# A change to a kernel

A Trainium2 kernel in raw Bass. Each change is traced through the code before it is run; then its result is given, and at the end why.

## The inputs

From the reference program:

~~~python
kernel_name = 'mk_adaln_d1_jaxref_r8_2f5bc7'
~~~

The reference program's inputs, by name, type and shape:

~~~text
L0_attn_x: float32 [16, 256, 128]
L0_attn_W_DQ: float32 [128, 32]
L0_attn_W_UQ: float32 [32, 128]
L0_attn_W_QR: float32 [32, 64]
L0_attn_W_DKV: float32 [128, 32]
L0_attn_W_UK: float32 [32, 128]
L0_attn_W_UV: float32 [32, 128]
L0_attn_W_KR: float32 [128, 4]
L0_attn_W_O: float32 [128, 128]
L0_ffn_norm_weight: float32 [128]
L0_ffn_router_weight: float32 [8, 128]
L0_ffn_gate_up_weight: float32 [8, 704, 128]
L0_ffn_down_weight: float32 [8, 128, 352]
L0_ffn_residual_alpha: float32 []
L0_c: float32 [16, 128]
L0_wmod: float32 [128, 768]
~~~

## The kernel

This version passes the check below. Parts that the changes do not touch are left out, as marked.

~~~python
import math
import numpy as np
import concourse.bass as bass
from concourse import mybir
from contextlib import ExitStack
B, S, D = 16, 256, 128
P = 128
T = S // P
H, DH, DR, DL = 16, 8, 4, 32
DQK = DH + DR
E, HID = 8, 352
HW = 3 * P
NT = B * T
NTOK = B * S
SG = 8
STATS_AFTER = {-1: 1, 0: 2, 1: 3}
LN_EPS, RMS_EPS = 1e-5, 1e-6
SCALE = 1.0 / math.sqrt(DQK)
E_HI = float(np.exp(np.float32(80.0) * np.float32(SCALE)))
E_LO = float(np.exp(np.float32(-80.0) * np.float32(SCALE)))
RG = 4
NQ = H // RG
ROWS = DH + 4 * DR
GROUP = 32
RR = H * DR + 3 * DR
STAGES = (-3, -2, -1, 0, 1, 2, 3)
VW = 32
HALF = 16
QBLK = NTOK // P + 1
QROWS = QBLK * P
DUMMY = E * QBLK
NBLK = (2 * NTOK) // P + E - 1
PAYW = D + 2
PADID = 1 << 20
C_ID, C_UT, C_ONE, C_MASK, C_TRIG = 0, 128, 256, 384, 512
C_IOTA = C_TRIG + 2 * S
C_BASE0 = C_IOTA + E
C_IDS = C_BASE0 + E
C_BLK = C_IDS + 4 * B
C_PAD = C_BLK + NBLK
CW = C_PAD + PAYW
W_DQ, W_DKV, W_UQR = 0, 128, 256
W_UKV = W_UQR + H * (DH + DR)
W_KR = W_UKV + 2 * H * DH
W_O = W_KR + 3 * DR
W_R = W_O + D
W_NW = W_R + E
W_AL = W_NW + 1
W_CT = W_AL + 1
WW = W_CT + B
F_Q, F_R = 0, 128
F_K = F_R + RR
F_V = F_K + 128
FW = F_V + 128
def adaln_kernel(nc, x, consts, wsmall, wmod, gup, down, out):
    fp32, bf16 = mybir.dt.float32, mybir.dt.bfloat16
    i32, u32 = mybir.dt.int32, mybir.dt.uint32
    ALU, ACT, AX = mybir.AluOpType, mybir.ActivationFunctionType, mybir.AxisListType
    queue = nc.dram_tensor("queue", [(DUMMY + 1) * P, PAYW], fp32).ap()
    ydram = nc.dram_tensor("ydram", [2 * NTOK, D], fp32).ap()
    qdram = nc.dram_tensor("qdram", [2, ROWS, RG, NQ, S], fp32).ap()
    kdram = nc.dram_tensor("kdram", [2, ROWS, RG, NQ, S], fp32).ap()
    modrow = nc.dram_tensor("modrow", [B, 5 * D], fp32).ap()
    ctx = ExitStack()
    with ctx:
        def sb(name, shape, dt=fp32):
            return ctx.enter_context(nc.sbuf_tensor(name, shape, dt))
        def sem(name):
            return ctx.enter_context(nc.semaphore(name))
        cst = sb("cst", [P, CW])
        ws = sb("ws", [P, WW])
        wm = sb("wm", [P, 6 * D])
        xall = sb("xall", [P, NT * D])
        gu = sb("gu", [P, E * 2 * HID])
        dn = sb("dn", [P, E * 3 * D])
        ut_bf = sb("ut_bf", [P, P], bf16)
        one_bf = sb("one_bf", [P, P], bf16)
        wf = sb("wf", [P, FW])
        st6 = sb("st6", [P, NT, 6])
        nmean1 = sb("nmean1", [P, NT])
        rstd1 = sb("rstd1", [P, NT])
        shift1 = sb("shift1", [P, NT])
        var1 = sb("var1", [P, NT])
        dm1 = sb("dm1", [P, SG])
        mhalf = sb("mhalf", [P, NT])
        epst = sb("epst", [P, 2 * T])
        scT = sb("scT", [P, B])
        saT = sb("saT", [P, B])
        ca1T = sb("ca1T", [P, B])
        mrow = sb("mrow", [B, 5 * D])
        msgn = sb("msgn", [B, D])
        mabs = sb("mabs", [B, D])
        alpha = sb("alpha", [P, 1])
        bc = sb("bc", [P, 2, 4 * D])
        xn = sb("xn", [P, T * D])
        hT = sb("hT", [P, 2, S])
        cont = sb("cont", [P, 2, 2, S])
        rope = sb("rope", [RR, 2, 2, S])
        stq = sb("stq", [P, 2, NQ, S])
        stk = sb("stk", [P, 2, NQ, S])
        va = sb("va", [P, 2, T, H * VW])
        pt = sb("pt", [P, NQ, RG, 2 * S])
        ot = sb("ot", [P, 2, S])
        rden = sb("rden", [P, T * H])
        at = sb("at", [P, T, H * DH])
        aTs = sb("aTs", [P, S])
        wog = sb("wog", [P, D])
        st2 = sb("st2", [P, T, 6])
        mv2 = sb("mv2", [P, T, 2])
        ve2 = sb("ve2", [P, T])
        rstd2 = sb("rstd2", [P, T])
        t1 = sb("t1", [P, T, D])
        h2 = sb("h2", [P, T, D])
        gbh = sb("gbh", [P, T, D])
        h2Ts = sb("h2Ts", [P, S])
        sqj = sb("sqj", [P, D])
        ss = sb("ss", [P, T])
        ve3 = sb("ve3", [P, T])
        rstd3 = sb("rstd3", [P, T])
        pl = sb("pl", [P, 2, T, 2, PAYW])
        lg = sb("lg", [P, T, E])
        mx = sb("mx", [P, T, 8])
        mi = sb("mi", [P, T, 8], u32)
        oh = sb("oh", [P, 2, T, 2, E])
        tot = sb("tot", [P, T * E], bf16)
        dif = sb("dif", [P, T])
        ex = sb("ex", [P, 2, T])
        den = sb("den", [P, T])
        base = sb("base", [P, E])
        pos = sb("pos", [P, T, E])
        pd = sb("pd", [P, T, 2, E])
        dest = sb("dest", [P, 2, T * 2], u32)
        SC = ctx.enter_context(nc.psum_tensor("SC", [P, RG, 512], fp32))
        OB, FA, FB, BK = (ctx.enter_context(nc.psum_tensor(n, [P, 512], fp32)) for n in ("OB", "FA", "FB", "BK"))
        ident = cst[:, C_ID:C_ID + P]
        names = """cst_in x_in0 x_in ws_in wm_in w_in bc_in0 bc_in1 modrow_out dummy_out
            z_va z_half bf_ready fold_done fold_ready st6_ready shift1_ready mv1_ready rstd1_ready
            sil_ready mod_done modt_ready
            mod_step mrow_ready sign_ready stat_step base_init
            xn_ready xT_done hT_ready cont_done rope_done v_done cont_ready rope_ready v_ready stq0 stq1 stk0 stk1
            sc_done exp_done clip_done pv_done o_ready ot_done rden_ready norm_done at_done ats_ready wog_ready
            wo_done x2_ready st2_ready mv2_ready ve2_ready rstd2_ready t1_ready h2_ready h2t_done h2ts_ready
            ss_ready ve3_ready rstd3_ready pl_ready gbh_ready base_ready lg_done lg_ready mx_ready mi_ready
            oh_ready tot_ready dif_ready ex_ready rank_done pos_ready bank_free pd_ready w_ready
            den_ready q_out k_out dest_ready c0_ready id_ready scat0 scat1""".split()
        s = {n: sem(n) for n in names}
        stq_in, stk_in = [s["stq0"], s["stq1"]], [s["stk0"], s["stk1"]]
        bc_in, scat = [s["bc_in0"], s["bc_in1"]], [s["scat0"], s["scat1"]]
        DMA = 16
        def need(eng, sm, value):
            if isinstance(value, int) and value <= 0:
                return
            eng.wait_ge(sm, value)
        def apart(eng):
            eng.wait_ge(s["cst_in"], DMA)
        def schedule(emit):
            for i in range(-3, B + 3):
                emit(i, *[0 <= i - behind < B for behind in STAGES])
        def batches(i):
            return [i - behind for behind in STAGES]
        def par(b):
            return b % 2
        def half(b):
            return b // 2
        def xtile(b, t=0, n=T):
            return slice((b * T + t) * D, (b * T + t + n) * D)
        def col(b):
            return slice(b, b + 1)
        NE1 = E - 1
        XBUF = 8
        UNR2 = XBUF
        M0, M1 = 2, (NBLK - 2) // UNR2
        cnt = sb("cnt", [P, E])
        cnti = sb("cnti", [P, E], i32)
        nbf = sb("nbf", [P, E])
        bend = sb("bend", [P, E])
        padi = sb("padi", [1, E], i32)
        wrow = sb("wrow", [P, E])
        ge = sb("ge", [1, NBLK, E])
        gw = sb("gw", [1, NBLK, NE1])
        bf_ = sb("bf_", [1, 3, NBLK])
        bi = sb("bi", [1, 2, NBLK], i32)
        xb = sb("xb", [P, XBUF, PAYW])
        xTs = sb("xTs", [P, 2, P])
        sg = sb("sg", [P, 2, HW])
        hidT = sb("hidT", [P, 2, HW])
        wgu = sb("wgu", [P, 2, 2, HW])
        ysb = sb("ysb", [P, XBUF, D])
        gba = stq[:, :, :, :].rearrange("p a j n -> p (a j n)").rearrange("p (b d) -> p b d", d=D)
        NCH = 8
        TCH = NT // NCH
        ybuf = [pt[:, 2 * n:2 * n + 2, :, :].rearrange("p j i c -> p (j i c)") for n in range(2)]
        GUB, XP, YP = (SC[:, 0:2, :], SC[:, 2:4, :]), (OB, FA), (FB, BK)
        names2 = """table_step table_ready pad_ready padded z_wgu wgu_ready gba_in xt_done xts_ready gu_done
            sg_ready hid_ready y_done y_ready yin0 yin1 yin2 yin3 yin4 yin5 yin6 yin7
            sum1 sum2 sum3 out_done""".split()
        s.update({n: sem(n) for n in names2})
        xb_in = [sem(f"xb_in{n}") for n in range(XBUF)]
        yscat = [sem(f"yscat{n}") for n in range(XBUF)]
        def nb_(k):
            return UNR2 * k[0] + k[1]
        def slot(k):
            return k[1] % XBUF
        def uses(k):
            return k[0] + k[1] // XBUF
        def block_steps(eng, step):
            step((0, -2), True, False, False)
            step((0, -1), True, True, False)
            step((0, 0), True, True, False)
            for n in range(1, M0 * UNR2):
                step((0, n), True, True, True)
            with eng.Fori(M0, M1) as m:
                for n in range(UNR2):
                    step((m, n), True, True, True)
            for n in range(M1 * UNR2, NBLK - 2):
                step((0, n), True, True, True)
            step((0, NBLK - 2), False, True, True)
            step((0, NBLK - 1), False, False, True)
            step((0, NBLK), False, False, True)
        REGS, LOADED = 8, 4
        def expert_registers(eng):
            experts = [eng.alloc_register(f"expert{n}") for n in range(REGS)]
            def load(k):
                n = LOADED if not isinstance(k[0], int) else min(LOADED, NBLK - nb_(k))
                if n <= 0:
                    return
                at = slice(nb_(k), nb_(k) + n) if isinstance(k[0], int) else bass.ds(k[0] * UNR2 + k[1], n)
                eng.reg_load([experts[(k[1] + c) % REGS] for c in range(n)], bi[0:1, 0, at])
            def expert(b):
                return nc.snap(experts[b[1] % REGS]).with_bounds(min_val=0, max_val=E - 1)
            return load, expert
        def plus(k, n):
            return (k[0], k[1] + n)
        block = ctx.enter_context(nc.Block())
        @block.sync
        def _(sp):
            xv = x.rearrange("b (t p) d -> p (b t) d", p=P)
            xs = xall[:, :].rearrange("p (n d) -> p n d", d=D)
            sp.dma_start(xs[:, 0:8, :], xv[:, 0:8, :]).then_inc(s["x_in0"], DMA)
            sp.dma_start(ws[:, :], wsmall).then_inc(s["ws_in"], DMA)
            sp.dma_start(wm[:, :], wmod).then_inc(s["wm_in"], DMA)
            sp.dma_start(cst[:, :], consts).then_inc(s["cst_in"], DMA)
            for n in range(1, 4):
                sp.dma_start(xs[:, 8 * n:8 * n + 8, :], xv[:, 8 * n:8 * n + 8, :]).then_inc(s["x_in"], DMA)
            sp.wait_ge(s["mrow_ready"], 1)
            sp.dma_start(modrow, mrow[:, :]).then_inc(s["modrow_out"], DMA)
            sp.wait_ge(s["cst_in"], DMA)
            sp.dma_start(queue[DUMMY * P:(DUMMY + 1) * P, :], cst[:, C_PAD:C_PAD + PAYW]).then_inc(s["dummy_out"], DMA)
            sp.wait_ge(s["modrow_out"], DMA)
            def load_bc(a):
                apart(sp)
                need(sp, s["gbh_ready"], a - 1)
                src = modrow[col(a), 0:4 * D].to_broadcast([P, 4 * D])
                sp.dma_start(bc[:, par(a), :], src).then_inc(bc_in[par(a)], DMA)
            def section(dram, f, first, rows):
                return dram[par(f)][first:first + rows].rearrange("r i j n -> (r i j) n")
            def keys_out(f):
                need(sp, s["cont_ready"], f + 1)
                need(sp, stk_in[par(f)], half(f) * (DMA * RG))
                sp.dma_start(section(kdram, f, 0, DH), cont[:, par(f), 1, :]).then_inc(s["k_out"], DMA)
                need(sp, s["rope_ready"], f + 1)
                for c in range(2):
                    rows = kdram[par(f)][DH + 2 * DR * c:DH + 2 * DR * (c + 1)].rearrange("r i j n -> r (i j) n")
                    src = rope[H * DR + DR * c:H * DR + DR * c + 2 * DR, par(f), c:c + 1, :]
                    sp.dma_start(rows, src.to_broadcast([2 * DR, H, S])).then_inc(s["k_out"], DMA)
            def queries_out(f):
                need(sp, stq_in[par(f)], half(f) * (DMA * RG))
                sp.dma_start(section(qdram, f, 0, DH), cont[:, par(f), 0, :]).then_inc(s["q_out"], DMA)
                for n in range(2):
                    rows = section(qdram, f, DH + 2 * DR * n, 2 * DR).rearrange("(c p) n -> p c n", c=2)
                    sp.dma_start(rows, rope[0:H * DR, par(f), :, :]).then_inc(s["q_out"], DMA)
            def stack(dram, dst, arrived, written, f):
                need(sp, s[written], 3 * DMA * (f + 1))
                need(sp, s["sc_done"], NQ * f - NQ)
                for i in range(RG):
                    sp.dma_start(dst[GROUP * i:GROUP * i + ROWS, par(f), :, :], dram[par(f)][:, i])\
                      .then_inc(arrived[par(f)], DMA)
            def emit(i, pre, front, vproj, attn, back, norm, route):
                g, f, v, a, r, u, q = batches(i)
                if vproj:
                    stack(kdram, stk, stk_in, "k_out", v)
                    stack(qdram, stq, stq_in, "q_out", v)
                if front:
                    keys_out(f)
                if attn:
                    load_bc(a)
                if front:
                    queries_out(f)
                if i == B - 2:
                    sp.dma_start(gu[:, :], gup).then_inc(s["w_in"], DMA)
                    sp.dma_start(dn[:, :], down).then_inc(s["w_in"], DMA)
            schedule(emit)
            sp.wait_ge(s["pad_ready"], 1)
            _, rows = nc.values_load_multi_w_load_instructions(
                padi[0:1, :], engines=[mybir.EngineType.SP], min_val=0, max_val=DUMMY * P - P)
            for row in rows:
                sp.dma_start(queue[bass.ds(row, P), :], cst[:, C_PAD:C_PAD + PAYW]).then_inc(s["padded"], DMA)
            def load(k, count, ready=lambda: None):
                first = nb_(k)
                at = slice(first, first + count) if isinstance(k[0], int) else bass.ds(k[0] * UNR2, count)
                apart(sp)
                _, rows = nc.values_load_multi_w_load_instructions(
                    bi[0:1, 1, at], engines=[mybir.EngineType.SP], min_val=0, max_val=DUMMY * P)
                ready()
                for n, row in enumerate(rows):
                    b = plus(k, n)
                    need(sp, yscat[slot(b)], uses(b) * DMA)
                    sp.dma_start(xb[:, slot(b), :], queue[bass.ds(row, P), :]).then_inc(xb_in[slot(b)], DMA)
            def queues_written():
                sp.wait_ge(scat[0], B // 2 * 4 * DMA)
                sp.wait_ge(scat[1], B // 2 * 4 * DMA)
                sp.wait_ge(s["dummy_out"], DMA)
                sp.wait_ge(s["padded"], E * DMA)
            sp.wait_ge(s["table_ready"], 1)
            load((0, 0), UNR2, queues_written)
            sp.wait_ge(s["pv_done"], 4 * B)
            gb_rows = modrow[:, 4 * D:5 * D].rearrange("(o b) d -> o b d", o=1)
            sp.dma_start(gba[:, :, :], gb_rows.to_broadcast([P, B, D])).then_inc(s["gba_in"], DMA)
            with sp.Fori(1, M1) as m:
                load((m, 0), UNR2)
            load((M1, 0), NBLK - M1 * UNR2)
            for n in range(XBUF):
                sp.wait_ge(yscat[n], (NBLK - n + XBUF - 1) // XBUF * DMA)
            yv = ydram.rearrange("(k n p) d -> p k n d", p=P, k=2)
            ov = out.rearrange("b (t p) d -> p (b t) d", p=P)
            for n in range(NCH):
                for k in range(2):
# ... lines 328 to 336 left out
        def _(pe):
# ... lines 338 to 344 left out
            def fold():
                pe.wait_ge(s["ws_in"], DMA)
                mm(FA[:, 0:F_K - 3 * DR], ws[0:DL, W_DQ:W_DQ + P], ws[0:DL, W_UQR:W_UKV], start=True, stop=True)
                mm(FB[:, 0:2 * H * DH], ws[0:DL, W_DKV:W_DKV + P], ws[0:DL, W_UKV:W_KR], start=True, stop=True)\
                    .then_inc(s["fold_done"], 1)
            fold()
            def scores(a, j):
                if j == 0:
                    need(pe, stq_in[par(a)], (half(a) + 1) * (DMA * RG))
                    need(pe, stk_in[par(a)], (half(a) + 1) * (DMA * RG))
                need(pe, s["exp_done"], NQ * a + j)
                for kt in range(T):
                    for i in range(RG):
                        at_ = slice(GROUP * i, GROUP * i + ROWS)
                        last = mm(SC[:, i, kt * S:S + kt * P], stk[at_, par(a), j, kt * P:(kt + 1) * P],
                                  stq[at_, par(a), j, kt * P:S], start=True, stop=True)
                last.then_inc(s["sc_done"], 1)
            def modulation_left():
                pe.wait_ge(s["modt_ready"], 1)
                pe.wait_ge(s["mrow_ready"], 1)
                pe.wait_ge(s["bf_ready"], 2)
            def values(a, j):
                need(pe, s["clip_done"], NQ * a + (j + 1))
# ... lines 368 to 380 left out
            def emit(i, pre, front, vproj, attn, back, norm, route):
                g, f, v, a, r, u, q = batches(i)
                if front:
                    if i == -2:
                        pe.wait_ge(s["fold_ready"], 1)
                    need(pe, s["xn_ready"], f + 1)
                    need(pe, s["cont_ready"], f)
# ... lines 388 to 395 left out
                if route:
                    need(pe, s["tot_ready"], q + 1)
                    R = FB[:, 0:3 * E]
# ... lines 399 to 517 left out
        def _(act):
# ... lines 519 to 521 left out
            def exps(a, j):
                need(act, s["sc_done"], NQ * a + (j + 1))
                need(act, s["pv_done"], NQ * a + (j - 3))
                af(pt[:, j, :, 0:S + P], SC[:, :, 0:S + P], ACT.Exp, scale=SCALE).then_inc(s["exp_done"], 1)
            def copy_out(r):
                need(act, s["pv_done"], NQ * r + NQ)
                need(act, s["ot_done"], r)
                af(ot[:, :, :].rearrange("p g n -> p (g n)"), OB[:, :], ACT.Copy).then_inc(s["o_ready"], 1)
            def normalise(g):
                groups = {0: 1, SG // T: 2, SG // T + 2: NT // SG}
                if g in groups:
                    act.wait_ge(s["shift1_ready"], groups[g])
                need(act, s["xT_done"], g)
                for t in range(T):
                    cols = slice(g * T + t, g * T + t + 1)
                    last = af(xn[:, t * D:(t + 1) * D], xall[:, xtile(g, t, 1)], ACT.Identity,
                              scale=rstd1[:, cols], bias=shift1[:, cols])
                last.then_inc(s["xn_ready"], 1)
            def emit(i, pre, front, vproj, attn, back, norm, route):
# ... lines 541 to 574 left out
                if vproj:
                    if i == -1:
                        act.wait_ge(s["z_va"], 2)
                    need(act, s["v_done"], v + 1)
                    need(act, s["pv_done"], NQ * v - NQ)
# ... lines 580 to 595 left out
                if norm:
                    need(act, s["rstd3_ready"], u + 1)
                    need(act, scat[par(u)], half(u) * (DMA * 4))
                    for t in range(T):
                        last = af(pl[:, par(u), t, :, 0:D], h2[:, t:t + 1, :].to_broadcast([P, 2, D]), ACT.Copy,
                                  scale=rstd3[:, t:t + 1])
                    last.then_inc(s["pl_ready"], 1)
# ... lines 603 to 626 left out
        def _(dve):
            V = nc.vector
            tt, ts, stt, cp = V.tensor_tensor, V.tensor_scalar, V.scalar_tensor_tensor, V.tensor_copy
            def stats(m):
                grp = slice(m * SG, (m + 1) * SG)
                for n in range(SG):
                    t = m * SG + n
                    V.bn_stats(st6[:, t, :], xall[:, t * D:(t + 1) * D]).then_inc(s["st6_ready"], 1)
                me, va_ = nmean1[:, grp], var1[:, grp]
                st = st6[:, grp, :]
                need(dve, s["st6_ready"], m * SG + SG)
                tt(me, st[:, :, 1], st[:, :, 4], ALU.add)
                tt(dm1[:, :], st[:, :, 1], st[:, :, 4], ALU.subtract)
# ... lines 640 to 645 left out
                stt(out=va_, in0=dm1[:, :], scalar=0.25, in1=va_, op0=ALU.mult, op1=ALU.add)\
                    .then_inc(s["mv1_ready"], 1)
            dve.wait_ge(s["x_in0"], DMA)
            stats(0)
# ... lines 650 to 653 left out
            dve.wait_ge(s["ws_in"], DMA)
            dve.wait_ge(s["fold_done"], 1)
            cp(wf[:, F_Q:F_K - 3 * DR], FA[:, 0:F_K - 3 * DR])
            cp(wf[:, F_K - 3 * DR:F_K], ws[:, W_KR:W_KR + 3 * DR])
            cp(wf[:, F_K:FW], FB[:, 0:2 * H * DH])
            ts(ws[:, W_R:W_R + E], ws[:, W_R:W_R + E], ws[:, W_NW:W_NW + 1], None, ALU.mult)\
                .then_inc(s["fold_ready"], 1)
            cp(ut_bf[:, :], cst[:, C_UT:C_UT + P]).then_inc(s["bf_ready"], 1)
            cp(one_bf[:, :], cst[:, C_ONE:C_ONE + P]).then_inc(s["bf_ready"], 1)
            cp(base[:, :], cst[:, C_BASE0:C_BASE0 + E]).then_inc(s["base_init"], 1)
            dve.wait_ge(s["mod_done"], 2)
# ... lines 665 to 683 left out
            def clip(a, j):
                need(dve, s["exp_done"], NQ * a + (j + 1))
                diag = pt[:, j, :, :].rearrange("p i (n c) -> p (i n) c", c=2 * P)[:, :, 0:P]
                mask = cst[:, C_MASK:C_MASK + P].rearrange("p (o c) -> p o c", o=1).to_broadcast([P, 2 * RG, P])
                stt(out=diag, in0=diag, scalar=E_LO, in1=mask, op0=ALU.max, op1=ALU.min)
                off = pt[:, j, :, P:2 * P]
                ts(off, off, E_LO, E_HI, ALU.max, ALU.min).then_inc(s["clip_done"], 1)
            def emit(i, pre, front, vproj, attn, back, norm, route):
                g, f, v, a, r, u, q = batches(i)
                if norm:
                    need(dve, s["ve2_ready"], u)
                    need(dve, s["wo_done"], u + 1)
                    tt(xall[:, xtile(u)], BK[:, S:S + T * D], xall[:, xtile(u)], ALU.add).then_inc(s["x2_ready"], 1)
                if back:
                    clip(r, 3)
                if norm:
                    need(dve, s["x2_ready"], u + 1)
                    for t in range(T):
                        last = V.bn_stats(st2[:, t, :], xall[:, xtile(u, t, 1)])
                    last.then_inc(s["st2_ready"], 1)
                    need(dve, s["st2_ready"], u + 1)
                    for t in range(T):
                        last = V.bn_aggr(mv2[:, t, :], st2[:, t, :])
                    last.then_inc(s["mv2_ready"], 1)
                if route:
                    need(dve, s["rank_done"], q + 1)
                    rank = FB[:, 0:3 * E]
                    tt(pos[:, :, :], rank[:, 0:T * E].rearrange("p (t e) -> p t e", e=E),
                       base[:, :].rearrange("p (o e) -> p o e", o=1).to_broadcast([P, T, E]), ALU.add)\
                        .then_inc(s["pos_ready"], 1)
                if norm:
                    need(dve, s["mv2_ready"], u + 1)
                    need(dve, bc_in[par(u)], (half(u) + 1) * DMA)
                    for t in range(T):
                        last = stt(out=t1[:, t, :], in0=xall[:, xtile(u, t, 1)], scalar=mv2[:, t, 0:1],
                                   in1=bc[:, par(u), D:2 * D], op0=ALU.subtract, op1=ALU.mult)
                    last.then_inc(s["t1_ready"], 1)
                if route:
                    need(dve, s["pos_ready"], q + 1)
                    tt(base[:, :], FB[:, 2 * E:3 * E], base[:, :], ALU.add).then_inc(s["bank_free"], 1)
                if attn:
                    clip(a, 0)
                if norm:
                    need(dve, s["t1_ready"], u + 1)
                    need(dve, s["rstd2_ready"], u + 1)
                    need(dve, s["pl_ready"], u)
                    need(dve, s["gbh_ready"], u)
                    for t in range(T):
                        last = stt(out=h2[:, t, :], in0=t1[:, t, :], scalar=rstd2[:, t:t + 1],
                                   in1=bc[:, par(u), 2 * D:3 * D], op0=ALU.mult, op1=ALU.add)
                    last.then_inc(s["h2_ready"], 1)
                if route:
                    need(dve, s["ex_ready"], q)
                    need(dve, s["rstd3_ready"], q + 1)
                    need(dve, s["mx_ready"], q + 1)
                    for t in range(T):
                        last = stt(out=dif[:, t:t + 1], in0=mx[:, t, 1:2], scalar=mx[:, t, 0:1],
                                   in1=rstd3[:, t:t + 1], op0=ALU.subtract, op1=ALU.mult)
                    last.then_inc(s["dif_ready"], 1)
                if front:
                    need(dve, s["rope_done"], f + 1)
                    need(dve, s["q_out"], 3 * DMA * (f - 1))
                    need(dve, s["k_out"], 3 * DMA * (f - 1))
                    tt(rope[:, par(f), :, :], FB[0:RR, 0:S].rearrange("p (o n) -> p o n", o=1).to_broadcast([RR, 2, S]),
                       cst[0:RR, C_TRIG:C_TRIG + 2 * S].rearrange("p (c n) -> p c n", c=2), ALU.mult)\
                        .then_inc(s["rope_ready"], 1)
                if route:
                    need(dve, s["oh_ready"], q + 1)
                    tt(pd[:, :, :, :], oh[:, par(q), :, :, :],
                       pos[:, :, :].rearrange("p t (o e) -> p t o e", o=1).to_broadcast([P, T, 2, E]), ALU.mult)\
                        .then_inc(s["pd_ready"], 1)
                if back:
                    need(dve, s["ot_done"], r + 1)
                    need(dve, s["at_done"], r)
                    heads = BK[:, :].rearrange("p (m w) -> p m w", w=HALF)
                    V.reciprocal(rden[:, :], heads[:, :, DH]).then_inc(s["rden_ready"], 1)
                if route:
                    need(dve, s["ex_ready"], q + 1)
                    ts(den[:, :], ex[:, par(q), :], 1.0, None, ALU.add).then_inc(s["den_ready"], 1)
                if back:
                    need(dve, s["rden_ready"], r + 1)
                    tt(at[:, :, :].rearrange("p t (m w) -> p (t m) w", w=DH), heads[:, :, 0:DH],
                       rden[:, :].rearrange("p (m o) -> p m o", o=1).to_broadcast([P, T * H, DH]), ALU.mult)\
                        .then_inc(s["norm_done"], 1)
                if route:
                    need(dve, s["pl_ready"], q + 1)
                    need(dve, s["den_ready"], q + 1)
                    V.reciprocal(pl[:, par(q), :, 0, D], den[:, :]).then_inc(s["c0_ready"], 1)
                    need(dve, s["pd_ready"], q + 1)
                    need(dve, scat[par(q)], half(q) * (DMA * 4))
                    with nc.allow_low_precision(reason="whole numbers of rows, written as integers"):
                        V.tensor_reduce(dest[:, par(q), :], pd[:, :, :, :].rearrange("p t k e -> p (t k) e"),
                                        AX.X, ALU.add).then_inc(s["dest_ready"], 1)
                    need(dve, s["c0_ready"], q + 1)
                    tt(pl[:, par(q), :, 1, D], ex[:, par(q), :], pl[:, par(q), :, 0, D], ALU.mult)\
                        .then_inc(s["w_ready"], 1)
                if attn:
                    clip(a, 1)
                    clip(a, 2)
                if norm:
                    need(dve, s["lg_done"], u + 1)
                    logits = FB[:, 0:T * E].rearrange("p (t e) -> p t e", e=E)
                    for t in range(T):
                        last = V.max(mx[:, t, :], logits[:, t, :])
                    last.then_inc(s["mx_ready"], 1)
                    need(dve, s["mx_ready"], u + 1)
                    for t in range(T):
                        last = V.max_index(mi[:, t, :], mx[:, t, :], logits[:, t, :])
                    last.then_inc(s["mi_ready"], 1)
                    need(dve, s["mi_ready"], u + 1)
                    ohr = oh[:, par(u), :, :, :]
                    tt(ohr, cst[:, C_IOTA:C_IOTA + E].rearrange("p (a o e) -> p a o e", a=1, o=1)
                       .to_broadcast([P, T, 2, E]),
                       mi[:, :, 0:2].rearrange("p t (k o) -> p t k o", o=1).to_broadcast([P, T, 2, E]), ALU.is_equal)\
                        .then_inc(s["oh_ready"], 1)
                    need(dve, s["oh_ready"], u + 1)
                    need(dve, s["rank_done"], u)
                    tt(tot[:, :].rearrange("p (t e) -> p t e", e=E), ohr[:, :, 0, :], ohr[:, :, 1, :], ALU.add)\
                        .then_inc(s["tot_ready"], 1)
                if i in STATS_AFTER:
                    dve.wait_ge(s["x_in"], 3 * DMA)
                    stats(STATS_AFTER[i])
            schedule(emit)
            V = nc.vector
            tt, ts, stt, cp = V.tensor_tensor, V.tensor_scalar, V.scalar_tensor_tensor, V.tensor_copy
            steps = [0]
            def chain(ins):
                steps[0] += 1
                ins.then_inc(s["table_step"], 1)
                dve.wait_ge(s["table_step"], steps[0])
            dve.wait_ge(s["bank_free"], B)
            cp(padi[:, :], base[0:1, :]).then_inc(s["pad_ready"], 1)
            tt(cnt[:, :], base[:, :], cst[:, C_BASE0:C_BASE0 + E], ALU.subtract)
            chain(V.memset(wrow[:, :], 1.0))
            chain(ts(cnti[:, :], cnt[:, :], float(P - 1), None, ALU.add))
            chain(ts(cnti[:, :], cnti[:, :], P.bit_length() - 1, None, ALU.arith_shift_right))
            chain(cp(nbf[:, :], cnti[:, :]))
            chain(V.tensor_tensor_scan(bend[:, :], wrow[:, :], nbf[:, :], 0.0, ALU.mult, ALU.add))
            J = cst[0:1, C_BLK:C_BLK + NBLK]
            tt(ge[:, :, :], J.rearrange("p (j o) -> p j o", o=1).to_broadcast([1, NBLK, E]),
               bend[0:1, :].rearrange("p (o e) -> p o e", o=1).to_broadcast([1, NBLK, E]), ALU.is_ge)
            chain(ts(wrow[:, :], nbf[:, :], -1.0, float(QBLK), ALU.mult, ALU.add))
            V.tensor_reduce(bf_[:, 0, :], ge[:, :, 0:NE1], AX.X, ALU.add)
            chain(tt(gw[:, :, :], ge[:, :, 0:NE1],
                     wrow[0:1, 0:NE1].rearrange("p (o e) -> p o e", o=1).to_broadcast([1, NBLK, NE1]), ALU.mult))
            chain(V.tensor_reduce(bf_[:, 1, :], gw[:, :, :], AX.X, ALU.add))
            chain(tt(bf_[:, 1, :], bf_[:, 1, :], J, ALU.add))
            chain(ts(bf_[:, 2, :], bf_[:, 1, :], -1.0, float(DUMMY), ALU.mult, ALU.add))
            chain(tt(bf_[:, 2, :], bf_[:, 2, :], ge[:, :, NE1], ALU.mult))
            chain(tt(bf_[:, 1, :], bf_[:, 1, :], bf_[:, 2, :], ALU.add))
            cp(bi[:, 0, :], bf_[:, 0, :])
            ts(bi[:, 1, :], bf_[:, 1, :], float(P), None, ALU.mult).then_inc(s["table_ready"], 1)
            def step(k, x, g, d):
                if x:
                    b = plus(k, 2)
                    need(dve, s["xt_done"], nb_(b) + 1)
                    need(dve, s["gu_done"], nb_(b) - 1)
                    cp(xTs[:, b[1] % 2, :], XP[b[1] % 2][:, 0:P]).then_inc(s["xts_ready"], 1)
                if g:
                    b = plus(k, 1)
                    need(dve, s["sg_ready"], nb_(b) + 1)
                    need(dve, s["y_done"], nb_(b) - 1)
                    tt(hidT[:, b[1] % 2, :], sg[:, b[1] % 2, :], GUB[b[1] % 2][:, 1, 0:HW], ALU.mult)\
                        .then_inc(s["hid_ready"], 1)
                if d:
                    b = plus(k, -1)
                    need(dve, s["y_done"], nb_(b) + 1)
                    need(dve, yscat[slot(b)], uses(b) * DMA)
                    ts(ysb[:, slot(b), :], YP[b[1] % 2][:, 0:D], xb[:, slot(b), D:D + 1], None, ALU.mult)\
                        .then_inc(s["y_ready"], 1)
            block_steps(dve, step)
            dve.wait_ge(s["gba_in"], DMA)
            bch = TCH // T
            for n in range(NCH):
                dve.wait_ge(s[f"yin{n}"], 2 * DMA)
                c0, c1 = n * TCH * D, (n + 1) * TCH * D
                tt(ybuf[0][:, c0:c1], ybuf[0][:, c0:c1], ybuf[1][:, c0:c1], ALU.add).then_inc(s["sum1"], 1)
                dve.wait_ge(s["sum1"], n + 1)
                for m in range(bch):
                    y = ybuf[0][:, c0 + m * T * D:c0 + (m + 1) * T * D].rearrange("p (t d) -> p t d", d=D)
                    last = tt(y, y, gba[:, n * bch + m:n * bch + m + 1, :].to_broadcast([P, T, D]), ALU.mult)
                last.then_inc(s["sum2"], 1)
        @block.gpsimd
        def _(pool):
            G = nc.gpsimd
            G.memset(epst[:, 0:T], LN_EPS)
            G.memset(epst[:, T:2 * T], RMS_EPS)
            G.memset(mhalf[:, :], -0.5).then_inc(s["z_half"], 1)
            pool.wait_ge(s["z_half"], 1)
            def finish_stats(m):
                grp = slice(m * SG, (m + 1) * SG)
                pool.wait_ge(s["mv1_ready"], m + 1)
                G.tensor_tensor(rstd1[:, grp], var1[:, grp], mhalf[:, 0:SG], ALU.pow).then_inc(s["rstd1_ready"], 1)
                pool.wait_ge(s["rstd1_ready"], m + 1)
                G.tensor_tensor(shift1[:, grp], nmean1[:, grp], rstd1[:, grp], ALU.mult)\
                    .then_inc(s["shift1_ready"], 1)
            finish_stats(0)
            pool.wait_ge(s["shift1_ready"], 1)
            G.memset(wgu[:, :, :, HID:HW], 0.0).then_inc(s["z_wgu"], 1)
            G.memset(va[:, :, :, :], 0.0).then_inc(s["z_va"], 1)
            pool.wait_ge(s["z_va"], 1)
            for hf in range(2):
                heads = va[:, :, :, hf * (H // 2) * VW:(hf + 1) * (H // 2) * VW].rearrange("p a t c -> p (a t) c")
                last = G.memset(heads.rearrange("p n (h w) -> p n h w", w=VW)[:, :, :, hf * HALF + DH], 1.0)
            last.then_inc(s["z_va"], 1)
            pool.wait_ge(s["z_va"], 2)
            def emit(i, pre, front, vproj, attn, back, norm, route):
                g, f, v, a, r, u, q = batches(i)
                if norm:
                    need(pool, s["mv2_ready"], u + 1)
                    G.tensor_tensor(ve2[:, :], mv2[:, :, 1], epst[:, 0:T], ALU.add).then_inc(s["ve2_ready"], 1)
                    need(pool, s["ve2_ready"], u + 1)
                    need(pool, s["h2_ready"], u)
                    G.tensor_tensor(rstd2[:, :], ve2[:, :], mhalf[:, 0:T], ALU.pow).then_inc(s["rstd2_ready"], 1)
                if back:
                    need(pool, bc_in[par(r)], (half(r) + 1) * DMA)
                    need(pool, s["wo_done"], r)
                    G.tensor_tensor(wog[:, :], ws[:, W_O:W_O + D], bc[:, par(r), 0:D], ALU.mult)\
                        .then_inc(s["wog_ready"], 1)
                if route:
                    need(pool, s["gbh_ready"], q + 1)
                    G.tensor_tensor(xall[:, xtile(q)], xall[:, xtile(q)], gbh[:, :, :].rearrange("p t d -> p (t d)"),
                                    ALU.add).then_inc(s["base_ready"], 1)
                    need(pool, s["pl_ready"], q + 1)
                    ids = cst[:, C_IDS + 2 * T * q:C_IDS + 2 * T * (q + 1)]
                    G.tensor_copy(pl[:, par(q), :, :, D + 1].bitcast(i32),
                                  ids.bitcast(i32).rearrange("p (t k) -> p t k", k=2)).then_inc(s["id_ready"], 1)
                if norm:
                    need(pool, s["h2_ready"], u + 1)
                    need(pool, s["base_ready"], u)
                    for t in range(T):
                        last = G.tensor_tensor(gbh[:, t, :], h2[:, t, :], bc[:, par(u), 3 * D:4 * D], ALU.mult)
                    last.then_inc(s["gbh_ready"], 1)
                    need(pool, s["ss_ready"], 2 * u + 2)
                    G.tensor_tensor(ve3[:, :], ss[:, :], epst[:, T:2 * T], ALU.add)\
                        .then_inc(s["ve3_ready"], 1)
                    need(pool, s["ve3_ready"], u + 1)
                    need(pool, s["dif_ready"], u)
                    need(pool, s["pl_ready"], u)
                    G.tensor_tensor(rstd3[:, :], ve3[:, :], mhalf[:, 0:T], ALU.pow).then_inc(s["rstd3_ready"], 1)
                if route:
                    need(pool, s["dest_ready"], q + 1)
                    need(pool, s["w_ready"], q + 1)
                    need(pool, s["id_ready"], q + 1)
                    for t in range(T):
                        for k in range(2):
                            G.indirect_dma_start(
                                queue, bass.IndirectOffsetOnAxis(dest[:, par(q), 2 * t + k:2 * t + k + 1], 0),
                                pl[:, par(q), t, k, :], None).then_inc(scat[par(q)], DMA)
                if i in STATS_AFTER:
                    finish_stats(STATS_AFTER[i])
            schedule(emit)
            G = nc.gpsimd
            below = G.to_reg(2 * NTOK - 2)
            bound = pool.alloc_register("bound")
            def step(k, x, g, d):
                if not d:
                    return
                b = plus(k, -1)
                need(pool, s["y_ready"], nb_(b) + 1)
                pool.reg_add(bound, below, 1)
                G.indirect_dma_start(ydram, bass.IndirectOffsetOnAxis(xb[:, slot(b), D + 1:D + 2].bitcast(u32), 0),
                                     ysb[:, slot(b), :], None, bounds_check=bound, oob_is_err=False)\
                 .then_inc(yscat[slot(b)], DMA)
            block_steps(pool, step)
            pool.wait_ge(s["base_ready"], B)
            for n in range(NCH):
                pool.wait_ge(s["sum2"], n + 1)
                c0, c1 = n * TCH * D, (n + 1) * TCH * D
                G.tensor_tensor(xall[:, c0:c1], xall[:, c0:c1], ybuf[0][:, c0:c1], ALU.add).then_inc(s["sum3"], 1)
def host_constants():
    c = np.zeros((P, CW), np.float32)
    p = np.arange(P)
    c[:, C_ID:C_ID + P] = np.eye(P)
    c[:, C_UT:C_UT + P] = p[:, None] < p[None, :]
    c[:, C_ONE:C_ONE + P] = 1.0
    c[:, C_MASK:C_MASK + P] = np.where(p[None, :] >= p[:, None], np.float32(E_HI), 0.0)
    inv = np.float32(10000.0) ** (-np.arange(0, DR, 2, dtype=np.float32) / np.float32(DR))
    ang = np.arange(S, dtype=np.float32)[:, None] * inv
    cos, sin = np.cos(ang).T, np.sin(ang).T
    comp = np.concatenate([np.arange(H * DR) // H, [0, 1, 2, 3, 1, 0, 3, 2, 0, 1, 2, 3]])
    c[0:RR, C_TRIG:C_TRIG + S] = cos[comp // 2]
    c[0:RR, C_TRIG + S:C_TRIG + 2 * S] = sin[comp // 2] * np.where(comp % 2, -1.0, 1.0)[:, None]
    c[:, C_IOTA:C_IOTA + E] = np.arange(E)
    c[:, C_BASE0:C_BASE0 + E] = np.arange(E) * QROWS
    for t in range(T):
        for k in range(2):
            for b in range(B):
                c[:, C_IDS + 2 * (T * b + t) + k] = (k * NTOK + b * S + t * P + p).astype(np.int32).view(np.float32)
    c[:, C_BLK:C_BLK + NBLK] = np.arange(NBLK)
    c[:, C_PAD + D + 1] = np.full(P, PADID, np.int32).view(np.float32)
    return c
def host_layout(a):
    w = np.zeros((P, WW), np.float32)
    def grouped(m, rows):
        return m.reshape(DL, NQ, RG, rows).transpose(0, 3, 2, 1).reshape(DL, H * rows)
    w[0:DL, W_DQ:W_DQ + D] = a["L0_attn_W_DQ"].T
    w[0:DL, W_DKV:W_DKV + D] = a["L0_attn_W_DKV"].T
    w[0:DL, W_UQR:W_UQR + H * DH] = grouped(a["L0_attn_W_UQ"], DH)
    w[0:DL, W_UQR + H * DH:W_UKV] = grouped(a["L0_attn_W_QR"], DR)
    w[0:DL, W_UKV:W_UKV + H * DH] = grouped(a["L0_attn_W_UK"], DH)
    uv = a["L0_attn_W_UV"].reshape(DL, 2, 2, RG, DH)
    w[0:DL, W_UKV + H * DH:W_KR] = uv.transpose(0, 2, 1, 3, 4).reshape(DL, H * DH)
    w[:, W_KR:W_KR + 3 * DR] = a["L0_attn_W_KR"][:, [0, 1, 2, 3, 1, 0, 3, 2, 0, 1, 2, 3]]
    w[:, W_O:W_O + D] = a["L0_attn_W_O"].reshape(2, 2, RG, DH, D).transpose(0, 2, 1, 3, 4).reshape(H * DH, D)
    w[:, W_R:W_R + E] = a["L0_ffn_router_weight"].T
    w[:, W_NW] = a["L0_ffn_norm_weight"]
    w[:, W_AL] = a["L0_ffn_residual_alpha"]
    w[:, W_CT:W_CT + B] = a["L0_c"].T
    gup = np.ascontiguousarray(a["L0_ffn_gate_up_weight"].transpose(2, 0, 1).reshape(P, E * 2 * HID))
    dn = np.zeros((E, 3 * P, D), np.float32)
    dn[:, 0:HID, :] = a["L0_ffn_down_weight"].transpose(0, 2, 1)
    dn = np.ascontiguousarray(dn.reshape(E, 3, P, D).transpose(2, 0, 1, 3).reshape(P, E * 3 * D))
    return w, gup, dn
def kernel(**inputs):
    import concourse.bacc as bacc
    from concourse.bass_utils import run_bass_kernel_spmd
    a = {k: np.asarray(v) for k, v in inputs.items()}
    w, gup, dn = host_layout(a)
    arrays = {"x": np.ascontiguousarray(a["L0_attn_x"]), "consts": host_constants(), "wsmall": w,
              "wmod": np.ascontiguousarray(a["L0_wmod"]), "gup": gup, "down": dn}
    nc = bacc.Bacc("TRN2", target_bir_lowering=False, num_devices=1)
    args = [nc.dram_tensor(n, v.shape, mybir.dt.float32, kind="ExternalInput").ap() for n, v in arrays.items()]
    out = nc.dram_tensor("out", (B, S, D), mybir.dt.float32, kind="ExternalOutput").ap()
    adaln_kernel(nc, *args, out)
    r = run_bass_kernel_spmd(nc, [arrays], core_ids=[0])
    return r.results[0]["out"]
~~~

## The check

Each version is built for the chip and then run in the instruction-level simulator with its race detector on. The run must end, and the outputs must be finite and agree with the reference within bounds. A version can fail by a data race, a semaphore race, a deadlock, NaN or inf, wrong values, a read of memory that it has not written, or a refusal by the build. The simulator fills memory that was never written with NaN and refuses most reads of bytes that still belong to an earlier tile.

## Change 1, to the kernel above

~~~diff
--- before.py
+++ after.py
@@ -30,7 +30,7 @@
 QROWS = QBLK * P
 DUMMY = E * QBLK
 NBLK = (2 * NTOK) // P + E - 1
-PAYW = D + 2
+PAYW = 2 * D
 PADID = 1 << 20
 C_ID, C_UT, C_ONE, C_MASK, C_TRIG = 0, 128, 256, 384, 512
 C_IOTA = C_TRIG + 2 * S
~~~

### Trace

1. The diff has one hunk: `PAYW = D + 2` (130) becomes `PAYW = 2 * D` (256). It alters `CW` through `C_PAD + PAYW`, hence `cst` and `consts`; the row width of DRAM `queue`; SBUF `pl` and `xb`; and every slice ending in `C_PAD + PAYW`. No semaphore, PSUM bank or loop bound contains it.

2. Constants. NBLK = 64 + 7 = 71, C_IDS = 1040, C_BLK = 1104, C_PAD = 1175, so CW goes from 1305 to 1431. `host_constants` builds `np.zeros((P, CW))` and sets `c[:, C_PAD + D + 1]` to PADID, so all 256 pad columns exist, zeros apart from column 129. The load `sp.dma_start(cst[:, :], consts)` has matching shapes. The pad source is fully written.

3. Space. Growth per partition is 126 words in `cst`, 8 x 126 in `pl`, 8 x 126 in `xb`: 2142 words, 8568 B. Summing the printed tensors at the new width: 15997 words up to `one_bf`, 35942 through `pt`, 40352 through `pl`, 42012 through `bi`, 44060 through `xb`, 48412 through `ysb`. That is 193,648 B, against about 208 KiB (212,992 B) usable by the Trainium skill's SBUF page. About 19 KB remain, so space is no obstacle as far as the printed allocations show.

4. DRAM `queue` is now (8 * 33 + 1) * 128 = 33,920 rows of 1024 B, about 34.7 MB, small beside 24 GiB. Row indices come from `dest`, `padi` and `bi`, in rows, not in elements; the scatter takes `IndirectOffsetOnAxis(dest..., 0)` on the whole-row axis. Wider rows leave the indices right.

5. Do the users of the payload still find their fields? The weight is `pl[:, par(q), :, k, D]`, read back as `xb[:, slot(b), D:D + 1]`; the id is column D + 1, read back at `xb[:, slot(b), D + 1:D + 2]`. Both positions are fixed by D. Fields keep their places. The PE's transpose read of `xb` is in lines left out.

6. Who writes each column of `pl`? Columns 0..127: the ScalarE `af(pl[:, par(u), t, :, 0:D], ...)`. Column 128: `V.reciprocal(pl[:, par(q), :, 0, D], ...)` for k = 0 and `tt(pl[:, par(q), :, 1, D], ...)` for k = 1. Column 129: `G.tensor_copy(pl[:, par(q), :, :, D + 1].bitcast(i32), ...)`. With 130 columns these covered each row completely. With 256, columns 130..255 have no printed writer. The printed GpSimd memsets cover `epst`, `mhalf`, `wgu` and `va` only. Stretches of ScalarE and VectorE code are left out, but the old width left nothing there for them to fill.

7. Who reads them? For q = 0, `G.indirect_dma_start(queue, ..., pl[:, par(q), t, k, :], None)` takes the full row, so each of the four scatters moves 128 x 126 words that no instruction wrote. For q = 1 the other parity slot is equally fresh; at q = 15 columns 130..255 of slot 1 are still unwritten. The waits before it, `dest_ready`, `w_ready`, `id_ready` at q + 1, order only the columns that have writers.

8. Could the stale columns be harmless? They go to `queue`, then `xb[:, slot(b), :]` by the whole-row load. The printed consumers use D and D + 1 only, so arithmetic would probably never meet the NaN and the output could be right. The check, however, names a read of memory not written as a failure, and the scatter is such a read regardless of use.

9. Ordering. The two-slot reuse of `pl` stays under `need(act, scat[par(u)], half(u) * (DMA * 4))`; the `xb` loads stay under `yscat[slot(b)]`. The number of DMAs and their increments are unchanged, so `queues_written` still counts 8 * 4 * 16 = 512 per parity. Each load remains one run of 1024 B per partition, far from the 65,535-descriptor limit the Trainium skill gives in its DMA page. Nothing new races or blocks.

10. Weighing: build, space, indices and waits hold. The one fault is certain on every schedule, the first scatter of batch 0 reading `pl` columns 130..255 without a writer. The doubt is whether a plain copy of NaN-filled bytes is refused, since the values are never consumed in the printed code. The forecast is a failure by reading unwritten memory.

Verdict before the run: it reads memory that it has not written, or goes out of bounds (chance of passing: 25 in 100).

### Result

The version read memory that it had not written, or went out of bounds.

~~~text
RuntimeError: Attempt to read data for sbuf tensor pl (id: 56) accessed memory that's partially uninitialized
~~~

## Trying a fix

Step 6 found this fault and step 7 its reader: the partially uninitialized tensor `pl` in the message is the one whose columns 130..255 lack a writer, since `PAYW = 2 * D` widened the scattered row. Those columns need a write ordered before the first scatter.

~~~diff
--- before.py
+++ after.py
@@ -869,4 +869,5 @@
             G.memset(epst[:, 0:T], LN_EPS)
             G.memset(epst[:, T:2 * T], RMS_EPS)
+            G.memset(pl[:, :, :, :, :].rearrange("p a t k c -> p (a t k) c")[:, :, D + 2:PAYW], 0.0)
             G.memset(mhalf[:, :], -0.5).then_inc(s["z_half"], 1)
             pool.wait_ge(s["z_half"], 1)
~~~

The memset fills columns 130..255 of all eight payload rows once, and no later write touches them. It precedes the `mhalf` memset, so the wait on `z_half` orders it before the scatters, as it does for `epst`. No count or allocation changes. The remaining risk is a left-out line that depends on the payload width, or a fault behind the first scatter, but rows, `xb` loads and pad blocks are consistent in the printed code. Chance of passing: 90 in 100.

The patched version passed the check.

The run confirms that, once the extra columns of `pl` are written, the check finds no other fault, and that it accepts the order of the memset before the scatters; the patched version was not run on a chip. The patch makes every scattered byte defined, which is what the check asks. On the printed lines it changes no value that the program uses, so there it only quiets the check. It keeps the wider rows and gives up no part of the change. Scattering only columns 0 to `D + 1` would not be enough alone: the whole-row loads into `xb` would then read columns of `queue` that nothing wrote, so they would have to be narrowed too. No run tested that.

## Why change 1 failed

The deciding rule is the check's own: a DMA copy's read of SBUF memory that was never written is a failure, even when no printed arithmetic uses the value. At the old width of 130 the three writers covered each row, so the whole-row scatter met only written columns.

On a chip the stale words would travel to `queue` and `xb`, but the printed consumers use `xb` columns `D` and `D + 1`, and the transposed result is taken as `XP[b[1] % 2][:, 0:P]`. The transpose's operand is left out; on these lines only the checker objects. A chip run: not run.

The trace in hindsight. The forecast was right. Step 6 decided it by listing the three writers against the new width, and step 7 named the whole-row scatter. Step 6 rested partly on an inference about left-out ScalarE and VectorE lines, and step 5 left the transpose of `xb` open. The result settles the doubt in step 10: a plain copy of unwritten bytes is refused although no printed arithmetic uses them. The patched version keeps the wider buffers and passed, so the space and index findings of steps 3 and 4 stand for the simulator check.

To carry over. When a constant that sets a payload row's width is enlarged, list the writers of every column and compare them with whole-row readers such as a scatter DMA; under this check, unused padding that such a reader copies must be written first.
